# A change to a kernel

A Trainium2 kernel in Tile for eight cores. Each change is traced through the code before it is run; then its result is given, and at the end why.

## The inputs

From the reference program:

~~~python
kernel_name = 'mk_hybrid_d1_jaxref_r8_a6402f'
~~~

The reference program's inputs, by name, type and shape, before any split over the cores:

~~~text
L0_attn_a_x: bfloat16 [16, 512, 128]
L0_attn_a_w_in: bfloat16 [384, 128]
L0_attn_a_b_in: bfloat16 [384]
L0_attn_a_w_out: bfloat16 [128, 128]
L0_attn_a_b_out: bfloat16 [128]
L0_attn_b_Wqkv: bfloat16 [384, 128]
L0_attn_b_Wo: bfloat16 [128, 128]
L0_attn_b_log_xi: bfloat16 [16]
L0_attn_b_pi_gate_logit: bfloat16 [16]
L0_attn_b_e_gate_logit: bfloat16 [16]
L0_ffn_gate_w: bfloat16 [16, 128]
L0_ffn_Wg: bfloat16 [16, 256, 128]
L0_ffn_Wu: bfloat16 [16, 256, 128]
L0_ffn_Wd: bfloat16 [16, 128, 256]
L0_ffn_Ws_g: bfloat16 [256, 128]
L0_ffn_Ws_u: bfloat16 [256, 128]
L0_ffn_Ws_d: bfloat16 [128, 256]
~~~

## The kernel

This version passes the check below.

~~~python
import math
import numpy as np
import concourse.bass as bass
import concourse.tile as tile
from concourse import mybir
F32 = mybir.dt.float32
BF = mybir.dt.bfloat16
HF = mybir.dt.float16
I32 = mybir.dt.int32
AF = mybir.ActivationFunctionType
OP = mybir.AluOpType
AX = mybir.AxisListType
NB = 2
H = 16
RS8 = 1.0 / math.sqrt(8.0)
NEG = -30000.0
BOUND = 60.0
MAGIC = 12582912.0
def input_shard_spec():
    return {"L0_attn_a_x": (("core_a", "core_b", "hbm"), None, None)}
def _consts():
    p = np.arange(128)
    ident = np.eye(128, dtype=np.float32)
    tri = (p[:, None] <= p[None, :]).astype(np.float32)
    ones = np.ones((128, 128), np.float32)
    mk = np.where(p[:, None] > p[None, :], NEG, 0.0).astype(np.float32)
    q64 = np.arange(64)
    mka = np.where((p[:, None] % 64) > q64[None, :], NEG, 0.0)
    mqa = np.where(q64[None, :] > (p[:, None] % 64), NEG, 0.0)
    iota1 = np.broadcast_to((np.arange(64) + 1.0)[None, :], (128, 64))
    ind = np.zeros((128, 512), np.float32)
    ind[0, 0::4] = 1.0
    cb = np.concatenate([ident, tri, ones, mk, mk.T, mka, mqa, iota1, ind], axis=1)
    tok = (np.arange(4)[None, :] * 128 + p[:, None]).astype(np.float32)
    kfrac = np.arange(0, 8, 2, dtype=np.float32) / np.float32(8)
    invf = (np.float32(math.pi) ** (np.float32(1.0) - kfrac)).astype(np.float32)
    th1 = (tok[:, :, None] * invf[None, None, :]).astype(np.float32)
    posc = tok - 256.0
    cf = np.concatenate([ident, th1.reshape(128, 16), posc, np.full((128, 4), -0.5, np.float32), ones], axis=1)
    return cb.astype(np.float16), cf.astype(np.float32)
def kernel(tc, ins, outs):
    nc = tc.nc
    V, A, G, T, S = nc.vector, nc.scalar, nc.gpsimd, nc.tensor, nc.sync
    out = outs[0]
    cb_np, cf_np = _consts()
    cb_d = nc.inline_tensor(cb_np, name="cbf")
    cf_d = nc.inline_tensor(cf_np, name="cfp")
    from contextlib import ExitStack
    es = ExitStack()
    with es:
        cp = es.enter_context(tc.tile_pool(name="cp", bufs=1))
        wp = es.enter_context(tc.tile_pool(name="wp", bufs=2))
        pp = es.enter_context(tc.tile_pool(name="pp", bufs=2, space=bass.MemoryType.PSUM))
        def PW(name="W"):
            return pp.tile([128, 512], F32, name="pw", tag="W", bufs=2)
        def PWB():
            return pp.tile([128, 1024], HF, name="pwb", tag="W", bufs=2)
        def PSB():
            return pp.tile([128, 2048], HF, name="psb", tag="S", bufs=3)
        def both(g0, g1, lead):
            for _ in range(lead):
                next(g0)
                yield
            live = [g0, g1]
            while live:
                for g in list(live):
                    try:
                        next(g)
                        yield
                    except StopIteration:
                        live.remove(g)
        def PS2():
            return pp.tile([128, 2, 512], F32, name="ps2", tag="S", bufs=3)
        def after(inst, dep):
            cls = mybir.DependencyClass.NoSync if inst.ins.engine == dep.ins.engine else mybir.DependencyClass.Sync
            tc.add_manual_dep(inst.ins, dep.ins.name, mybir.DependencyInfo(cls, mybir.DependencyReason.DATA),
                              reason="order")
            return inst
        mark = {}
        PX = ins["L0_attn_a_x"]
        xs_all = cp.tile([128, NB, 128], BF, name="xs")
        S.dma_start(out=xs_all[:], in_=PX[:, :, :].rearrange("b (p r) d -> p b r d", r=4)[:, :, 0, :])
        xs = [xs_all[:, b:b + 1, :] for b in range(NB)]
        cf = cp.tile([128, cf_np.shape[1]], F32, name="cf")
        S.dma_start(out=cf[:], in_=cf_d[:, :])
        winT = cp.tile([128, 1, 384], BF, name="winT")
        S.dma_start_transpose(out=winT[:], in_=ins["L0_attn_a_w_in"][:, :])
        binb = cp.tile([128, 384], BF, name="binb")
        S.dma_start(out=binb[:], in_=ins["L0_attn_a_b_in"][:].unsqueeze(0).to_broadcast([128, 384]))
        cb = cp.tile([128, cb_np.shape[1]], HF, name="cb")
        S.dma_start(out=cb[:], in_=cb_d[:, :])
        gv = cp.tile([128, 3, 16], BF, name="gv")
        for i, nm in enumerate(["L0_attn_b_pi_gate_logit", "L0_attn_b_e_gate_logit", "L0_attn_b_log_xi"]):
            S.dma_start(out=gv[:, i, :], in_=ins[nm][:].unsqueeze(0).to_broadcast([128, 16]))
        woaT = cp.tile([128, 1, 128], BF, name="woaT")
        S.dma_start_transpose(out=woaT[:], in_=ins["L0_attn_a_w_out"][:, :])
        bout = cp.tile([1, 128], BF, name="bout")
        S.dma_start(out=bout[:], in_=ins["L0_attn_a_b_out"][:].unsqueeze(0))
        xb_all = cp.tile([128, NB, 4, 128], BF, name="xb")
        S.dma_start(out=xb_all[:], in_=PX[:, :, :].rearrange("b (j p) d -> p b j d", p=128))
        xb = [xb_all[:, b] for b in range(NB)]
        gwT = cp.tile([128, 1, 16], BF, name="gwT")
        S.dma_start_transpose(out=gwT[:], in_=ins["L0_ffn_gate_w"][:, :])
        wqkvT = cp.tile([128, 1, 384], BF, name="wqkvT")
        S.dma_start_transpose(out=wqkvT[:], in_=ins["L0_attn_b_Wqkv"][:, :])
        wobT = cp.tile([128, 1, 128], BF, name="wobT")
        S.dma_start_transpose(out=wobT[:], in_=ins["L0_attn_b_Wo"][:, :])
        wsg = cp.tile([128, 1, 256], BF, name="wsg")
        S.dma_start_transpose(out=wsg[:], in_=ins["L0_ffn_Ws_g"][:, :])
        wsu = cp.tile([128, 1, 256], BF, name="wsu")
        S.dma_start_transpose(out=wsu[:], in_=ins["L0_ffn_Ws_u"][:, :])
        wsd = cp.tile([128, 2, 128], BF, name="wsd")
        S.dma_start_transpose(out=wsd[:], in_=ins["L0_ffn_Ws_d"][:, :])
        wgT = cp.tile([128, 1, 4096], BF, name="wgT")
        S.dma_start_transpose(out=wgT[:], in_=ins["L0_ffn_Wg"][:, :, :].rearrange("e f d -> (e f) d"))
        wuT = cp.tile([128, 1, 4096], BF, name="wuT")
        S.dma_start_transpose(out=wuT[:], in_=ins["L0_ffn_Wu"][:, :, :].rearrange("e f d -> (e f) d"))
        wdT = cp.tile([128, 2, 2048], BF, name="wdT")
        S.dma_start_transpose(out=wdT[:], in_=ins["L0_ffn_Wd"][:, :, :].rearrange("e d f -> (e d) f"))
        o = 0
        def take(w):
            nonlocal o
            r = cb[:, o:o + w]
            o += w
            return r
        ident = take(128)
        tri = take(128)
        ones = take(128)
        mk_kq = take(128)
        mk_qk = take(128)
        mka = take(64)
        mqa = take(64)
        iota1 = take(64).rearrange("p (s t) -> p s t", t=2).unsqueeze(1).to_broadcast([128, 16, 32, 2])
        ind = take(512)
        identf = cf[:, 0:128]
        th1 = cf[:, 128:144].rearrange("p (j f) -> p j f", f=4)
        posc = cf[:, 144:148]
        mhalf = cf[:, 148:152]
        onesf = cf[:, 152:280]
        zeros = cp.tile([1, 288], HF, name="zeros")
        G.memset(zeros[:], 0.0)
        QK, VA = [], []
        for b in range(NB):
            t = cp.tile([128, 4, 2, 16, 32], HF, name=f"QK{b}")
            QK.append(t)
            v = cp.tile([128, 4, 16, 9], HF, name=f"VA{b}")
            VA.append(v)
        win32 = cp.tile([128, 384], F32, name="win32")
        G.tensor_copy(win32[:], winT[:, 0, :])
        def layernorm(x, nb, outb, out32=None, act=()):
            st = wp.tile([128, 4, 6], F32, name="st")
            mv = wp.tile([128, 4, 2], F32, name="mv")
            for j in range(nb):
                V.bn_stats(st[:, j, :], x[:, j, :])
            for j in range(nb):
                V.bn_aggr(mv[:, j, :], st[:, j, :])
            ve = wp.tile([128, 4], F32, name="ve")
            V.tensor_scalar(ve[:, 0:nb], mv[:, 0:nb, 1], 1e-5, None, op0=OP.add)
            rs = wp.tile([128, 4], F32, name="rs")
            G.tensor_tensor(rs[:, 0:nb], ve[:, 0:nb], mhalf[:, 0:nb], op=OP.pow)
            dst = out32 if out32 is not None else outb
            if act:
                nm = wp.tile([128, 4], F32, name="lnm")
                V.scalar_tensor_tensor(nm[:, 0:nb], mv[:, 0:nb, 0], -1.0, rs[:, 0:nb], op0=OP.mult, op1=OP.mult)
            for j in range(nb):
                if j in act:
                    A.activation(out=dst[:, j, :], in_=x[:, j, :], func=AF.Identity, scale=rs[:, j:j + 1],
                                 bias=nm[:, j:j + 1])
                else:
                    V.tensor_scalar(dst[:, j, :], x[:, j, :], mv[:, j, 0:1], rs[:, j:j + 1],
                                    op0=OP.subtract, op1=OP.mult)
            if out32 is not None and outb is not None:
                G.tensor_copy(outb[:, 0:nb, :], out32[:, 0:nb, :])
        def attn_a(b):
            xn = wp.tile([128, 1, 128], F32, name="xna")
            layernorm(xs[b], 1, None, xn)
            pt = PW()
            T.transpose(pt[:, 0:128], xn[:, 0, :], identf)
            yield
            xnT = wp.tile([128, 128], F32, name="xnaT")
            V.tensor_copy(xnT[:], pt[:, 0:128])
            pq = PW()
            T.matmul(pq[:, 0:384], xnT[:], win32[:], start=True, stop=True)
            yield
            qkv = wp.tile([128, 48, 8], F32, name="qkva")
            V.tensor_tensor(qkv[:].rearrange("p h d -> p (h d)"), pq[:, 0:384], binb[:], op=OP.add)
            qk = wp.tile([128, 32, 32], HF, name="qka")
            V.memset(qk[:].rearrange("p h r -> p (h r)"), 0.0)
            G.memset(qk[:, 16:32, 24:25], 1.0)
            V.tensor_copy(qk[:, :, 0:8], qkv[:, 0:32, :])
            V.tensor_tensor(qk[:, 0:16, 8:16], qkv[:, 0:16, :], qk[:, 0:16, 0:8], op=OP.subtract)
            V.tensor_tensor(qk[:, 16:32, 16:24], qkv[:, 16:32, :], qk[:, 16:32, 0:8], op=OP.subtract)
            G.tensor_copy(qk[:, 0:16, 16:24], qk[:, 0:16, 0:8])
            G.tensor_copy(qk[:, 16:32, 8:16], qk[:, 16:32, 0:8])
            va = wp.tile([128, 16, 17], HF, name="vaa")
            G.memset(va[:, :, 16:17], 1.0)
            V.tensor_copy(va[:, :, 0:8], qkv[:, 32:48, :])
            V.tensor_tensor(va[:, :, 8:16], qkv[:, 32:48, :], va[:, :, 0:8], op=OP.subtract)
            yield
            ptq = PWB()
            for g in range(8):
                T.transpose(ptq[:, 128 * g:128 * g + 128], qk[:, 4 * g:4 * g + 4, :], ident)
            qkT = wp.tile([128, 8, 128], HF, name="qkaT")
            mark["qkT"] = V.tensor_copy(qkT[:], ptq[:].rearrange("p (a b) -> p a b", b=128))
            def QT(h, sg_):
                return qkT[32 * (h % 4):32 * (h % 4) + 24, h // 4, 64 * sg_:64 * sg_ + 64]
            def KT(h, sg_):
                return qkT[32 * (h % 4):32 * (h % 4) + 24, 4 + h // 4, 64 * sg_:64 * sg_ + 64]
            mx = wp.tile([128, 4, 4], F32, name="mxa")
            for t2 in range(2):
                yield
                s1 = PS2()
                s1v = s1[:, :, 0:256].rearrange("p a (g k) -> p a g k", k=64)
                for g in range(4):
                    for a in range(2):
                        h = 4 * g + 2 * t2 + a
                        for sg_ in range(2):
                            T.matmul(s1v[64 * sg_:64 * sg_ + 64, a, g, :], QT(h, sg_), KT(h, sg_), start=(g == 0),
                                     stop=False, skip_group_check=True)
                for a in range(2):
                    T.matmul(s1v[:, a], ident, mqa.unsqueeze(1).to_broadcast([128, 4, 64]), start=False, stop=True,
                             skip_group_check=True)
                V.tensor_reduce(out=mx[:, 2 * t2:2 * t2 + 2, :], in_=s1v, axis=AX.X, op=OP.max)
            V.tensor_scalar(qk[:, 0:16, 24].rearrange("p (g a) -> p a g", a=4), mx[:], -1.0, None, op0=OP.mult)
            yield
            ptq2 = PWB()
            for g in range(4):
                T.transpose(ptq2[:, 128 * g:128 * g + 128], qk[:, 4 * g:4 * g + 4, :], ident)
            qT2 = wp.tile([128, 4, 128], HF, name="qaT2")
            V.tensor_copy(qT2[:], ptq2[:, 0:512].rearrange("p (a b) -> p a b", b=128))
            pT = wp.tile([128, 4, 4, 64], HF, name="pTa")
            for t2 in range(2):
                yield
                s2 = PS2()
                s2v = s2[:, :, 0:256].rearrange("p a (g k) -> p a g k", k=64)
                for g in range(4):
                    for a in range(2):
                        r0 = 32 * (2 * t2 + a)
                        for sg_ in range(2):
                            sl = slice(64 * sg_, 64 * sg_ + 64)
                            T.matmul(s2v[sl, a, g, :], qkT[r0:r0 + 25, 4 + g, sl], qT2[r0:r0 + 25, g, sl],
                                     start=(g == 0), stop=False, skip_group_check=True)
                for a in range(2):
                    T.matmul(s2v[:, a], ident, mka.unsqueeze(1).to_broadcast([128, 4, 64]), start=False, stop=True,
                             skip_group_check=True)
                mark["pTa"] = A.activation(out=pT[:, 2 * t2:2 * t2 + 2], in_=s2v, func=AF.Exp, scale=RS8)
            yield
            po = PW()
            pov = po[:, 0:272].rearrange("p (h d) -> p h d", d=17)
            for h in range(H):
                for sg_ in range(2):
                    sl = slice(64 * sg_, 64 * sg_ + 64)
                    T.matmul(pov[sl, h, :], pT[sl, h % 4, h // 4, :], va[sl, h, :], start=True, stop=True,
                             skip_group_check=True)
            rc = wp.tile([128, 16], F32, name="rca")
            mark["pv"] = V.reciprocal(rc[:], pov[:, :, 16])
            ol = wp.tile([128, 16, 8], F32, name="ola")
            V.tensor_copy(ol[:], pov[:, :, 8:16])
            on = wp.tile([128, 16, 8], F32, name="ona")
            V.tensor_tensor(on[:], pov[:, :, 0:8], ol[:], op=OP.add)
            V.tensor_tensor(on[:], on[:], rc[:].unsqueeze(2).to_broadcast([128, 16, 8]), op=OP.mult)
            yield
            pot = PW()
            T.transpose(pot[:, 0:128], on[:].rearrange("p h d -> p (h d)"), identf)
            oT = wp.tile([128, 2, 128, 4], HF, name="oTa")
            V.memset(oT[:].rearrange("p a s r -> p (a s r)"), 0.0)
            V.tensor_copy(oT[:, 0, :, 0], pot[:, 0:128])
            V.tensor_tensor(oT[:, 1, :, 0], pot[:, 0:128], oT[:, 0, :, 0], op=OP.subtract)
            oTf = oT[:].rearrange("p a s r -> p a (s r)")
            pr = PW()
            for j in range(4):
                js = slice(128 * j, 128 * j + 128)
                T.matmul(pr[:, js], oTf[:, 0, js], woaT[:, 0, :], start=True, stop=False)
                T.matmul(pr[:, js], oTf[:, 1, js], woaT[:, 0, :], start=False, stop=False)
                T.matmul(pr[:, js], ind[0:1, js], bout[:], start=False, stop=True)
            y = wp.tile([128, 4, 128], F32, name="x1", tag=f"x1_{b}", bufs=1)
            V.tensor_tensor(y[:], pr[:].rearrange("p (j d) -> p j d", d=128), xb[b], op=OP.add)
            x1[b] = y
        def head_tiles():
            hd = {"sc": wp.tile([128, 2, 4, 16], F32, name="sc", bufs=1),
                  "scb": wp.tile([128, 2, 4, 16], HF, name="scb", bufs=1)}
            for b in range(NB):
                hd["hb", b] = wp.tile([128, 4, 128], HF, name="hb")
                hd["hT", b] = wp.tile([128, 512], HF, name="hT")
            return hd
        def head(b, x, hd):
            h32 = wp.tile([128, 4, 128], F32, name="h32", bufs=2)
            layernorm(x, 4, hd["hb", b], h32, act=(2, 3))
            yield
            pt = PW()
            for j in range(4):
                T.transpose(pt[:, 128 * j:128 * j + 128], h32[:, j, :], identf)
            hT32 = wp.tile([128, 512], F32, name="hT32", bufs=1)
            A.copy(hT32[:], pt[:])
            V.tensor_copy(hd["hT", b][:], pt[:])
            yield
            pl = PW()
            lg = pl[:, 0:64].rearrange("p (j e) -> p j e", e=16)
            for j in range(4):
                T.matmul(lg[:, j, :], hT32[:, 128 * j:128 * j + 128], gw32[:], start=True, stop=True,
                         skip_group_check=True)
            yield
            mx = wp.tile([128, 4], F32, name="mxg")
            V.tensor_reduce(out=mx[:], in_=lg, axis=AX.X, op=OP.max)
            lm = wp.tile([128, 4, 16], F32, name="lm")
            V.tensor_tensor(lm[:], lg, mx[:].unsqueeze(2).to_broadcast([128, 4, 16]), op=OP.subtract)
            ex = wp.tile([128, 4, 16], F32, name="ex")
            hd["exi"] = A.activation(out=ex[:], in_=lm[:], func=AF.Exp)
            yield
            sm = wp.tile([128, 4], F32, name="smg")
            V.tensor_reduce(out=sm[:], in_=ex[:], axis=AX.X, op=OP.add)
            rc = wp.tile([128, 4], F32, name="rcg")
            V.reciprocal(rc[:], sm[:])
            sl = slice(2 * b, 2 * b + 2)
            V.tensor_tensor(hd["sc"][:, :, sl, :], ex[:].rearrange("p (q r) e -> p r q e", r=2),
                            rc[:].rearrange("p (q r) -> p r q", r=2).unsqueeze(3).to_broadcast([128, 2, 2, 16]),
                            op=OP.mult)
            mark["soft"] = G.tensor_copy(hd["scb"][:, :, sl, :], hd["sc"][:, :, sl, :])
        def ffn(xin, li, hd, ys=None):
            x16, hs, xg, wsl, selT, sel, eo = [{} for _ in range(7)]
            hT = [hd["hT", b] for b in range(NB)]
            hb = [hd["hb", b] for b in range(NB)]
            sc, scb, exi = hd["sc"], hd["scb"], hd["exi"]
            if li == 1:
                for b in range(NB):
                    x16[b] = wp.tile([128, 4, 128], HF, name="x16")
                    after(G.tensor_copy(x16[b][:], xin[b][:]), mark["soft"])
            ps = PW()
            for par in range(2):
                sct = T.transpose(ps[0:64, 128 * par:128 * par + 128], sc[:, par].rearrange("p a e -> p (a e)"), identf)
            scT = wp.tile([64, 256], F32, name="scT", bufs=1)
            V.tensor_copy(scT[:], ps[0:64, 0:256])
            top = wp.tile([64, 64], F32, name="top", bufs=1)
            wk = wp.tile([64, 256], F32, name="wk", bufs=1)
            def shared(b, f):
                gu = PS2()
                after(T.matmul(gu[:, 0, :], wsg[:, 0, 128 * f:128 * f + 128], hT[b][:], start=True, stop=True), sct)
                T.matmul(gu[:, 1, :], wsu[:, 0, 128 * f:128 * f + 128], hT[b][:], start=True, stop=True)
                gl = wp.tile([128, 512], HF, name="gls")
                after(A.activation(out=gl[:], in_=gu[:, 0, :], func=AF.Gelu), exi)
                if f == 0:
                    hs[b] = wp.tile([128, 2, 512], HF, name="hs")
                V.tensor_tensor(hs[b][:, f, :], gl[:], gu[:, 1, :], op=OP.mult)
            cur = scT
            for r in range(8):
                V.max(top[:, 8 * r:8 * r + 8], cur[:])
                if r < 7:
                    V.match_replace(wk[:], top[:, 8 * r:8 * r + 8], cur[:], -1e30)
                    cur = wk
                if r % 2 == 0:
                    shared(r // 4, (r // 2) % 2)
                yield
            tsw = wp.tile([64, 64], F32, name="tsw", bufs=1)
            V.stream_shuffle(tsw[:], top[:], [(i + 16) % 32 for i in range(32)])
            tm = wp.tile([64, 64], F32, name="tm", bufs=1)
            V.tensor_tensor(tm[:], top[:], tsw[:, ::-1], op=OP.max)
            thr = wp.tile([64, 1], F32, name="thr")
            V.tensor_reduce(out=thr[:], in_=tm[:], axis=AX.X, op=OP.min)
            msk = wp.tile([64, 256], HF, name="msk", bufs=1)
            V.tensor_scalar(msk[:], scT[:], thr[:], None, op0=OP.is_ge)
            yield
            pm = PWB()
            for par in range(2):
                T.transpose(pm[:, 64 * par:64 * par + 64], msk[:, 128 * par:128 * par + 128], ident[0:64, 0:64])
            mt = wp.tile([128, 4, 2, 16], HF, name="mt")
            V.tensor_copy(mt[:].rearrange("p q r e -> p r q e"),
                          pm[:, 0:128].rearrange("p (r q e) -> p r q e", r=2, e=16))
            mtv = mt[:].rearrange("p (b a) r e -> p b (a r) e", b=2)
            pc = PW()
            pos = pc[:, 0:128].rearrange("p (b j e) -> p b j e", b=2, e=16)
            for i in range(3):
                T.matmul(pos[:, :, i + 1:4, :], ones, mtv[:, :, i:i + 1, :].to_broadcast([128, 2, 3 - i, 16]),
                         start=(i == 0), stop=False, skip_group_check=True)
            T.matmul(pc[:, 0:128], tri, mt[:].rearrange("p q r e -> p (q r e)"), start=False, stop=True,
                     skip_group_check=True)
            pmk = wp.tile([128, 8, 16, 2], HF, name="pmk", bufs=1)
            V.tensor_tensor(pmk[:], pc[:, 0:128].rearrange("p (j e) -> p j e", e=16).unsqueeze(3)
                            .to_broadcast([128, 8, 16, 2]),
                            mt[:].rearrange("p q r e -> p (q r) e").unsqueeze(3).to_broadcast([128, 8, 16, 2]),
                            op=OP.mult)
            yield
            for b in range(NB):
                sel[b] = wp.tile([128, 4, 16, 64], HF, name="sel")
                selT[b] = wp.tile([128, 8, 512], HF, name="selT")
                for j in range(4):
                    V.tensor_tensor(sel[b][:, j].rearrange("p e (s t) -> p e s t", t=2), iota1,
                                      pmk[:, 4 * b + j].unsqueeze(2).to_broadcast([128, 16, 32, 2]), op=OP.is_equal)
                    S.dma_start_transpose(out=selT[b][:, :, 128 * j:128 * j + 128],
                                          in_=sel[b][:, j].rearrange("p e s -> p (e s)"))
                    yield
            for b in range(NB):
                sf = sel[b][:].rearrange("p j e s -> p j (e s)")
                xg[b] = wp.tile([128, 16, 64], HF, name="xg")
                pg2 = PS2()
                for n in range(2):
                    pg = pg2[:, n, :]
                    for j in range(4):
                        T.matmul(pg, hb[b][:, j, :], sf[:, j, 512 * n:512 * n + 512], start=(j == 0), stop=(j == 3))
                    A.copy(xg[b][:, 8 * n:8 * n + 8, :].rearrange("p e s -> p (e s)"), pg)
                    yield
                pwt = PW()
                wv = pwt[:, 0:16].rearrange("p (q e) -> p q e", e=2)
                for q in range(8):
                    for j in range(4):
                        T.matmul(wv[:, q, :], sf[:, j, 128 * q:128 * q + 128],
                                 scb[:, j % 2, 2 * b + j // 2, 2 * q:2 * q + 2], start=(j == 0), stop=(j == 3),
                                 skip_group_check=True)
                wsl[b] = wp.tile([128, 8], F32, name="wsl")
                V.tensor_copy(wsl[b][0:64, :], wv[0:64, :, 0])
                V.tensor_copy(wsl[b][64:128, :], wv[64:128, :, 1])
                yield
            mark["selT"] = selT
            bk = [ffn_back(b, xin[b], li, None if ys is None else ys[b], x16, hs[b], xg[b], wsl[b], selT[b])
                  for b in range(NB)]
            yield from both(bk[0], bk[1], 5 if li == 1 else 1)
        def ffn_back(b, x, li, y, x16, hs, xg, wsl, selT):
            if li == 1:
                x16 = x16[b]
            eo = wp.tile([128, 8, 128], HF, name="eo")
            for e4 in range(4):
                yield
                gu = PS2()
                g4 = gu[:, 0, :].rearrange("p (e f s) -> p e f s", f=2, s=64)
                u4 = gu[:, 1, :].rearrange("p (e f s) -> p e f s", f=2, s=64)
                for ee in range(4):
                    e = 4 * e4 + ee
                    for f in range(2):
                        c0 = e * 256 + f * 128
                        T.matmul(g4[:, ee, f, :], wgT[:, 0, c0:c0 + 128], xg[:, e, :], start=True, stop=True,
                                 skip_group_check=True)
                        T.matmul(u4[:, ee, f, :], wuT[:, 0, c0:c0 + 128], xg[:, e, :], start=True, stop=True,
                                 skip_group_check=True)
                gl = wp.tile([128, 512], HF, name="gle")
                A.activation(out=gl[:], in_=gu[:, 0, :], func=AF.Gelu)
                he = wp.tile([128, 4, 2, 64], HF, name="he")
                V.tensor_tensor(he[:].rearrange("p e f s -> p (e f s)"), gl[:], gu[:, 1, :], op=OP.mult)
                pe_ = PW()
                for ee in range(4):
                    e = 4 * e4 + ee
                    sl = slice(64 * (ee % 2), 64 * (ee % 2) + 64)
                    for f in range(2):
                        T.matmul(pe_[sl, 128 * (ee // 2):128 * (ee // 2) + 128], he[:, ee, f, :],
                                 wdT[:, f, 128 * e:128 * e + 128], start=(f == 0), stop=(f == 1),
                                 skip_group_check=True)
                V.tensor_tensor(eo[:, 2 * e4:2 * e4 + 2, :], pe_[:, 0:256].rearrange("p (q d) -> p q d", d=128),
                                wsl[:, 2 * e4:2 * e4 + 2].unsqueeze(2).to_broadcast([128, 2, 128]), op=OP.mult)
            yield
            po = PW()
            for j in range(4):
                js = slice(128 * j, 128 * j + 128)
                tk = js if li == 0 else slice(j, 512, 4)
                if li == 1:
                    for jj in range(4):
                        T.matmul(po[32 * jj:32 * jj + 32, js], ident[:, j:128:4], x16[:, jj, :], start=True, stop=False,
                                 skip_group_check=True)
                for f in range(2):
                    T.matmul(po[:, js], hs[:, f, tk], wsd[:, f, :], start=(f == 0 and li == 0), stop=False,
                             skip_group_check=True)
                for q in range(8):
                    T.matmul(po[:, js], selT[:, q, tk], eo[:, q, :], start=False, stop=(q == 7),
                             skip_group_check=True)
            if li == 0:
                y = wp.tile([128, 4, 128], F32, name="xf", tag=f"xf{li}_{b}", bufs=1)
                V.tensor_tensor(y[:], po[:].rearrange("p (j d) -> p j d", d=128), x[:], op=OP.add)
                x2[b] = y
            else:
                yf = y[:].rearrange("p j d -> p (j d)")
                V.tensor_copy(yf[:, 0:256], po[:, 0:256])
                A.copy(yf[:, 256:512], po[:, 256:512])
        def make_qT(b, qT, c):
            for g2 in range(2):
                ptb = PWB()
                for gg in range(2):
                    for j in range(4):
                        T.transpose(ptb[:, 512 * gg + 128 * j:512 * gg + 128 * j + 128],
                                    QK[b][:, j, c, 8 * g2 + 4 * gg:8 * g2 + 4 * gg + 4, :], ident)
                t = wp.tile([128, 2, 512], HF, name="qkT", tag=f"qkT{c}{g2}")
                V.tensor_copy(t[:].rearrange("p c t -> p (c t)"), ptb[:])
                for gg in range(2):
                    qT[c, 2 * g2 + gg] = t[:, gg, :]
        def attn_b(b, x):
            xn = wp.tile([128, 4, 128], HF, name="xnb", tag="hb")
            layernorm(x, 4, xn)
            pt = PWB()
            for j in range(4):
                T.transpose(pt[:, 128 * j:128 * j + 128], xn[:, j, :], ident)
            yield
            xnT = wp.tile([128, 512], HF, name="xnbT")
            V.tensor_copy(xnT[:], pt[:, 0:512])
            qk, va = QK[b], VA[b]
            n2 = wp.tile([128, 4, 2, 16], F32, name="n2")
            tcv = tcos[:].rearrange("p (j g) -> p j g", j=4)
            tsv = tsin[:].rearrange("p (j g) t -> p j g t", j=4)
            for j in range(4):
                yield
                pq = PW()
                T.matmul(pq[:, 0:384], xnT[:, 128 * j:128 * j + 128], wqkvT[:, 0, :], start=True, stop=True)
                sq = wp.tile([128, 32, 8], F32, name="sq")
                A.activation(out=sq[:].rearrange("p h d -> p (h d)"), in_=pq[:, 0:256], func=AF.Square)
                V.tensor_reduce(out=n2[:, j].rearrange("p c h -> p (c h)"), in_=sq[:], axis=AX.X, op=OP.add)
                t1 = wp.tile([128, 2, 64, 2], F32, name="t1")
                t2 = wp.tile([128, 2, 64, 2], F32, name="t2")
                for c in range(2):
                    pv = pq[:, 128 * c:128 * c + 128].rearrange("p (g t) -> p g t", t=2)
                    V.tensor_tensor(t1[:, c], pv, tcv[:, j, :].unsqueeze(2).to_broadcast([128, 64, 2]), op=OP.mult)
                    V.tensor_tensor(t2[:, c], pv[:, :, ::-1], tsv[:, j], op=OP.mult)
                G.tensor_tensor(qk[:, j, :, :, 0:8],
                                t1[:].rearrange("p c (h f) t -> p c h (f t)", h=16),
                                t2[:].rearrange("p c (h f) t -> p c h (f t)", h=16), op=OP.add)
                A.copy(va[:, j, :, 0:8], pq[:, 256:384].rearrange("p (h d) -> p h d", d=8))
            yield
            qT = {}
            make_qT(b, qT, 1)
            yield
            n1 = wp.tile([128, 16], F32, name="n1")
            V.tensor_reduce(out=n1[:], in_=n2[:, :, 1, :].rearrange("p j h -> p h j"), axis=AX.X, op=OP.max)
            pn = PW()
            T.transpose(pn[0:16, 0:128], n1[:], identf)
            km = wp.tile([16, 1], F32, name="km")
            V.tensor_reduce(out=km[:], in_=pn[0:16, 0:128], axis=AX.X, op=OP.max)
            dg = wp.tile([16, 16], F32, name="dg")
            V.tensor_scalar(dg[:], identf[0:16, 0:16], km[:], None, op0=OP.mult)
            pf = PW()
            T.matmul(pf[:, 0:16], onesf[0:16, :], dg[:], start=True, stop=True)
            qk2 = wp.tile([128, 4, 16], F32, name="qk2")
            V.tensor_tensor(qk2[:], n2[:, :, 0, :], pf[:, 0:16].unsqueeze(1).to_broadcast([128, 4, 16]), op=OP.mult)
            bd = BOUND * math.sqrt(8.0)
            V.tensor_scalar(qk2[:], qk2[:], -0.5 / bd, 0.5 * bd, op0=OP.mult, op1=OP.add)
            V.scalar_tensor_tensor(qk2[:], qk2[:], 0.0, esh[:].unsqueeze(1).to_broadcast([128, 4, 16]),
                                   op0=OP.min, op1=OP.add)
            V.tensor_scalar(qk[:, :, 0, :, 12], qk2[:], -60000.0, None, op0=OP.max)
            yield
            make_qT(b, qT, 0)
            yield "qT"
            on = wp.tile([128, 4, 16, 8], HF, name="onb")
            rmin = wp.tile([128, 2], F32, name="rmin")
            for hf in range(2):
                po = pp.tile([128, 4, 8, 9], F32, name="po", tag="W", bufs=2)
                T.matmul(po[:], zeros[0:1, 0:128], zeros[0:1, 0:288], start=True, stop=False, skip_group_check=True)
                for hp in range(4):
                    for kbs in ((0,), (1,), (2, 3)):
                        yield
                        ps = PS2()
                        offs = {}
                        n = 0
                        for kb in kbs:
                            offs[kb] = n
                            n += 512 - 128 * kb
                        for kb in kbs:
                            c0 = offs[kb]
                            w = 512 - 128 * kb
                            for i in range(2):
                                h = 8 * hf + 2 * hp + i
                                r0 = 32 * (h % 4)
                                T.matmul(ps[:, i, c0:c0 + w], qT[1, h // 4][r0:r0 + 32, 128 * kb:128 * kb + 128],
                                         qT[0, h // 4][r0:r0 + 32, 128 * kb:512], start=True, stop=True,
                                         skip_group_check=True)
                        pT = wp.tile([128, 2, 512], BF, name="pTb", bufs=4)
                        A.activation(out=pT[:, :, 0:n], in_=ps[:, :, 0:n], func=AF.Exp, scale=RS8)
                        if len(kbs) == 1:
                            dg_ = pT[:, :, 0:128]
                            V.tensor_tensor(dg_, dg_, trib[:].unsqueeze(1).to_broadcast([128, 2, 128]), op=OP.mult)
                        else:
                            dg_ = pT[:].rearrange("p i (a c) -> p i a c", a=2)[:, :, :, 0:128]
                            V.tensor_tensor(dg_, dg_, trib[:].unsqueeze(1).unsqueeze(1)
                                            .to_broadcast([128, 2, 2, 128]), op=OP.mult)
                        for i in range(2):
                            h = 8 * hf + 2 * hp + i
                            for kb in kbs:
                                for qb in range(kb, 4):
                                    c0 = offs[kb] + 128 * (qb - kb)
                                    T.matmul(po[:, qb, h % 8, :], pT[:, i, c0:c0 + 128], va[:, kb, h, :],
                                             start=False, stop=(kb == qb), skip_group_check=True)
                V.tensor_reduce(out=rmin[:, hf:hf + 1], in_=po[:, :, :, 8], axis=AX.XY, op=OP.min)
                rc = wp.tile([128, 4, 8], F32, name="rcb")
                V.reciprocal(rc[:], po[:, :, :, 8])
                for j in range(4):
                    V.tensor_tensor(on[:, j, 8 * hf:8 * hf + 8, :], po[:, j, :, 0:8],
                                    rc[:, j, :].unsqueeze(2).to_broadcast([128, 8, 8]), op=OP.mult)
            yield
            V.tensor_scalar(bad[:, 2 * b:2 * b + 2], rmin[:], 1e-27, None, op0=OP.is_lt)
            x3[b] = wp.tile([128, 4, 128], F32, name="x3", tag=f"x1_{b}", bufs=1)
            out_b(b, x, on, x3[b])
        def out_b(b, x, on, y):
            ptb = PWB()
            for j in range(4):
                T.transpose(ptb[:, 128 * j:128 * j + 128], on[:, j].rearrange("p h d -> p (h d)"), ident)
            oT = wp.tile([128, 512], HF, name="oTb")
            V.tensor_copy(oT[:], ptb[:, 0:512])
            pr = PW()
            for j in range(4):
                js = slice(128 * j, 128 * j + 128)
                T.matmul(pr[:, js], oT[:, js], wobT[:, 0, :], start=True, stop=True)
            V.tensor_tensor(y[:], pr[:].rearrange("p (j d) -> p j d", d=128), x[:], op=OP.add)
        def attn_b_slow(b, x, y):
            qT = {}
            make_qT(b, qT, 1)
            make_qT(b, qT, 0)
            va = VA[b]
            on = wp.tile([128, 4, 16, 8], HF, name="onb")
            for h in range(H):
                r0 = 32 * (h % 4)
                st = [PS2(), PS2()]
                sv = [st[0][:, 0, 0:128], st[0][:, 1, 0:256], st[1][:, 0, 0:384], st[1][:, 1, 0:512]]
                mx = wp.tile([128, 4], F32, name="mxs")
                for qb in range(4):
                    nk = 128 * (qb + 1)
                    T.matmul(sv[qb][:, nk - 128:nk], ident, mk_qk, start=True, stop=False, skip_group_check=True)
                    T.matmul(sv[qb], qT[0, h // 4][r0:r0 + 12, 128 * qb:128 * qb + 128],
                             qT[1, h // 4][r0:r0 + 12, 0:nk], start=False, stop=True, skip_group_check=True)
                    V.tensor_reduce(out=mx[:, qb:qb + 1], in_=sv[qb], axis=AX.X, op=OP.max)
                nm = wp.tile([128, 4], F32, name="nms")
                V.tensor_scalar(nm[:], mx[:], -RS8, None, op0=OP.mult)
                po = PW()
                pov = po[:, 0:36].rearrange("p (q d) -> p q d", d=9)
                for qb in range(4):
                    nk = 128 * (qb + 1)
                    pe_ = wp.tile([128, 512], HF, name="pes", tag="gls")
                    A.activation(out=pe_[:, 0:nk], in_=sv[qb], func=AF.Exp, scale=RS8, bias=nm[:, qb:qb + 1])
                    ptb = PWB()
                    for kb in range(qb + 1):
                        T.transpose(ptb[:, 128 * kb:128 * kb + 128], pe_[:, 128 * kb:128 * kb + 128], ident)
                    pts = wp.tile([128, 512], HF, name="pts", tag="gle")
                    A.copy(pts[:, 0:nk], ptb[:, 0:nk])
                    for kb in range(qb + 1):
                        T.matmul(pov[:, qb, :], pts[:, 128 * kb:128 * kb + 128], va[:, kb, h, :],
                                 start=(kb == 0), stop=(kb == qb), skip_group_check=True)
                rc = wp.tile([128, 4], F32, name="rcs")
                V.reciprocal(rc[:], pov[:, :, 8])
                V.tensor_tensor(on[:, :, h, :], pov[:, :, 0:8], rc[:].unsqueeze(2).to_broadcast([128, 4, 8]),
                                op=OP.mult)
            out_b(b, x, on, y)
        def part(g, mark=None):
            for m in g:
                if mark is not None and m == mark:
                    return
                yield
        def drive(*ps):
            live = [[g, 0, n] for g, n in ps]
            while live:
                q = min(live, key=lambda t: t[1] / t[2])
                try:
                    next(q[0])
                    q[1] += 1
                except StopIteration:
                    live.remove(q)
        x1, x2, x3, x4 = [None] * 2, [None] * 2, [None] * 2, [None] * 2
        drive((attn_a(0), 10), (attn_a(1), 10))
        ge = cp.tile([128, 3, 16], F32, name="ge")
        after(A.activation(out=ge[:], in_=gv[:], func=AF.Exp, scale=-1.0), mark["qkT"])
        sg = cp.tile([128, 2, 16], F32, name="sg")
        V.tensor_scalar(sg[:], ge[:, 0:2, :], 1.0, None, op0=OP.add)
        sgr = cp.tile([128, 2, 16], F32, name="sgr")
        V.reciprocal(sgr[:], sg[:])
        cdec = cp.tile([128, 16], F32, name="cdec")
        V.tensor_tensor(cdec[:], sgr[:, 1, :], ge[:, 2, :], op=OP.mult)
        V.tensor_scalar(cdec[:], cdec[:], math.sqrt(8.0), None, op0=OP.mult)
        chi = cp.tile([128, 16], HF, name="chi")
        V.tensor_copy(chi[:], cdec[:])
        clo = cp.tile([128, 16], HF, name="clo")
        V.tensor_tensor(clo[:], cdec[:], chi[:], op=OP.subtract)
        esh = cp.tile([128, 16], F32, name="esh")
        V.tensor_scalar(esh[:], cdec[:], -127.0, 25.0 * math.sqrt(8.0), op0=OP.mult, op1=OP.add)
        V.tensor_scalar(esh[:], esh[:], 0.0, None, op0=OP.min)
        gw32 = cp.tile([128, 16], F32, name="gw32")
        after(G.tensor_copy(gw32[:], gwT[:, 0, :]), mark["qkT"])
        th = cp.tile([128, 4, 16, 4], F32, name="th")
        for j in range(4):
            V.tensor_tensor(th[:, j], th1[:, j, :].unsqueeze(1).to_broadcast([128, 16, 4]),
                            sgr[:, 0, :].unsqueeze(2).to_broadcast([128, 16, 4]), op=OP.mult)
        thf = th[:].rearrange("p j h f -> p (j h f)")
        nn = cp.tile([128, 256], F32, name="nn")
        V.tensor_scalar(nn[:], thf, 1.0 / (2 * math.pi), MAGIC, op0=OP.mult, op1=OP.add)
        V.tensor_scalar(nn[:], nn[:], MAGIC, None, op0=OP.subtract)
        rr = cp.tile([128, 256], F32, name="rr")
        V.scalar_tensor_tensor(rr[:], nn[:], -6.28125, thf, op0=OP.mult, op1=OP.add)
        V.scalar_tensor_tensor(rr[:], nn[:], -(2 * math.pi - 6.28125), rr[:], op0=OP.mult, op1=OP.add)
        V.tensor_scalar(rr[:], rr[:], 3.1415925, -3.1415925, op0=OP.min, op1=OP.max)
        ra = cp.tile([128, 256], F32, name="ra")
        V.scalar_tensor_tensor(ra[:], rr[:], -1.0, rr[:], op0=OP.mult, op1=OP.min)
        V.tensor_scalar(ra[:], ra[:], math.pi / 2, None, op0=OP.add)
        tcos = cp.tile([128, 256], F32, name="tcos")
        after(A.activation(out=tcos[:], in_=ra[:], func=AF.Sin), mark["pTa"])
        tsin = cp.tile([128, 256, 2], F32, name="tsin")
        after(A.activation(out=tsin[:, :, 1], in_=rr[:], func=AF.Sin), mark["pTa"])
        V.tensor_scalar(tsin[:, :, 0], tsin[:, :, 1], -1.0, None, op0=OP.mult)
        def aug(b):
            t = QK[b]
            after(G.memset(t[:].rearrange("p j c h r -> p (j c h r)"), 0.0), mark["soft"])
            G.memset(VA[b][:], 1.0)
            for r, src in ((8, chi), (9, clo)):
                G.tensor_copy(t[:, :, 0, :, r], src[:].unsqueeze(1).to_broadcast([128, 4, 16]))
                G.tensor_scalar(t[:, :, 1, :, r + 2], src[:].unsqueeze(1).to_broadcast([128, 4, 16]), -1.0, None,
                                op0=OP.mult)
                G.tensor_copy(t[:, :, 0, :, r + 2], posc.unsqueeze(2).to_broadcast([128, 4, 16]))
                G.tensor_copy(t[:, :, 1, :, r], posc.unsqueeze(2).to_broadcast([128, 4, 16]))
            G.memset(t[:, :, 1, :, 12], 1.0)
        bad = cp.tile([128, 4], F32, name="bad")
        trib = cp.tile([128, 128], BF, name="trib")
        after(G.tensor_copy(trib[:], tri), mark["pv"])
        for b in range(NB):
            x4[b] = cp.tile([128, 4, 128], BF, name=f"x4_{b}")
        hd0 = head_tiles()
        drive((head(0, x1[0], hd0), 1), (head(1, x1[1], hd0), 1.2))
        for b in range(NB):
            aug(b)
        drive((ffn(x1, 0, hd0), 1))
        b0, b1 = attn_b(0, x2[0]), attn_b(1, x2[1])
        drive((part(b0, "qT"), 8))
        drive((b0, 25), (part(b1, "qT"), 16))
        hd1 = head_tiles()
        drive((b1, 25), (head(0, x3[0], hd1), 12))
        pb = PW()
        T.matmul(pb[0:1, 0:4], onesf[:, 0:1], bad[:], start=True, stop=True)
        fl = wp.tile([1, 1], F32, name="fl")
        V.tensor_reduce(out=fl[:], in_=pb[0:1, 0:4], axis=AX.X, op=OP.add)
        fi = wp.tile([1, 1], I32, name="fi")
        V.tensor_copy(fi[:], fl[:])
        nbad = nc.values_load(fi[0:1, 0:1], engines=(mybir.EngineType.Activation, mybir.EngineType.PE,
                                                     mybir.EngineType.DVE, mybir.EngineType.Pool),
                              min_val=0, max_val=512)
        drive((head(1, x3[1], hd1), 1))
        with tc.If(nbad > 0):
            for b in range(NB):
                attn_b_slow(b, x2[b], x3[b])
                drive((head(b, x3[b], hd1), 1))
        ov = out[:, :, :].rearrange("(r b) (p j) d -> b p r (j d)", b=2, j=4)
        def exchange(b):
            ev = QK[b][:].rearrange("p j c h r -> p (j c h r)").rearrange("p (r f) -> p r f", r=8).bitcast(BF)
            mine = x4[b][:].rearrange("p j d -> p (j d)")
            if b == 0:
                for i in range(NB):
                    G.tensor_copy(QK[i][:, 0, 0, 0, 0:1], mark["selT"][0][:, 0, 384:385])
                    G.tensor_copy(QK[i][:, 0, 0, 0, 0:1], mark["selT"][1][:, 0, 384:385])
            with tc.collective(replica_groups=[list(range(8))], shared_outs=[ev], sems=1) as cc:
                (recv,) = cc.sems
                inc = cc.remote_dma_broadcast_einops(ev, mine, remote_sem=recv, repeat="R p f -> S p R f")
                cc.wait_inc(recv, inc, acquire=[ev])
            for r in range(0, 8, 4):
                S.dma_start(out=ov[b, :, r:r + 4], in_=ev[:, r:r + 4, :])
        drive((ffn(x3, 1, hd1, x4), 1))
        exchange(0)
        exchange(1)
~~~

## The check

Each version is built for the chip and then run in the instruction-level simulator with its race detector on. The run must end, and the outputs must be finite and agree with the reference within bounds. A version can fail by a data race, a semaphore race, a deadlock, NaN or inf, wrong values, a read of memory that it has not written, or a refusal by the build. The simulator fills memory that was never written with NaN and refuses most reads of bytes that still belong to an earlier tile. Tile gives a tile its slot at its first write; tiles of one tag take their slots in the order in which the code first writes them, while other ready work may be reordered; a deadlock over slots is found when the kernel is built.

## Change 1, to the kernel above

~~~diff
--- before.py
+++ after.py
@@ -51,10 +51,14 @@
         cp = es.enter_context(tc.tile_pool(name="cp", bufs=1))
         wp = es.enter_context(tc.tile_pool(name="wp", bufs=2))
         pp = es.enter_context(tc.tile_pool(name="pp", bufs=2, space=bass.MemoryType.PSUM))
+        turn = {"n": 0, "alone": False}
+        def wtag():
+            turn["n"] ^= 1
+            return "W1" if turn["alone"] or turn["n"] else "W0"
         def PW(name="W"):
-            return pp.tile([128, 512], F32, name="pw", tag="W", bufs=2)
+            return pp.tile([128, 512], F32, name="pw", tag=wtag(), bufs=1)
         def PWB():
-            return pp.tile([128, 1024], HF, name="pwb", tag="W", bufs=2)
+            return pp.tile([128, 1024], HF, name="pwb", tag=wtag(), bufs=1)
         def PSB():
             return pp.tile([128, 2048], HF, name="psb", tag="S", bufs=3)
         def both(g0, g1, lead):
@@ -535,7 +539,7 @@
             on = wp.tile([128, 4, 16, 8], HF, name="onb")
             rmin = wp.tile([128, 2], F32, name="rmin")
             for hf in range(2):
-                po = pp.tile([128, 4, 8, 9], F32, name="po", tag="W", bufs=2)
+                po = pp.tile([128, 4, 8, 9], F32, name="po", tag="W0", bufs=1)
                 T.matmul(po[:], zeros[0:1, 0:128], zeros[0:1, 0:288], start=True, stop=False, skip_group_check=True)
                 for hp in range(4):
                     for kbs in ((0,), (1,), (2, 3)):
@@ -707,9 +711,11 @@
         drive((ffn(x1, 0, hd0), 1))
         b0, b1 = attn_b(0, x2[0]), attn_b(1, x2[1])
         drive((part(b0, "qT"), 8))
+        turn["alone"] = True
         drive((b0, 25), (part(b1, "qT"), 16))
         hd1 = head_tiles()
         drive((b1, 25), (head(0, x3[0], hd1), 12))
+        turn["alone"] = False
         pb = PW()
         T.matmul(pb[0:1, 0:4], onesf[:, 0:1], bad[:], start=True, stop=True)
         fl = wp.tile([1, 1], F32, name="fl")
~~~

### Trace

1. The hunks, in diff order.
   - Hunk 1 adds `turn` and `wtag()`. `PW()` and `PWB()` move from tag "W" with `bufs=2` to "W0" or "W1" with `bufs=1`, the tag being chosen at the call.
   - Hunk 2 moves `po` of `attn_b` to tag "W0", `bufs=1`.
   - Hunk 3 sets `turn["alone"] = True` before the two `drive` calls that run attention loops and `False` before `pb = PW()`.

2. PSUM space. A `PW` tile is 512 × 4 = 2048 bytes, a `PWB` tile 1024 × 2 = 2048, and `po` 4·8·9·4 = 1152, padded to one bank. W0 and W1 take one bank each; tag "S" takes 3 × 2 = 6. The total is 8 banks, which the Trainium skill gives as the whole of PSUM. It fits exactly.

3. `wtag()` by hand. `n` starts at 0, so call 1 makes it 1 and returns "W1", call 2 returns "W0", call 3 "W1". With `alone` set, every call returns "W1". With `alone` clear, tile k and tile k+2 always share a tag with one slot, so k+2 cannot be first written until every accessor of k has finished. Earlier, k+2 could also use the slot of k+1. The question is whether any tile k has an accessor that depends on tile k+2.

4. `attn_a`, both batches. `pt` is read by `xnT` before the same chain calls `pq`; `ptq` is read by `qkT` before `ptq2`; `po`, `pot` and `pr` follow in the same way. The other batch's tile may be in between, but its readers depend on their own chain. A reader emitted after a yield is ready work and can be placed. No cycle here.

5. `head` and `ffn`. `pl` is held over a yield, but its readers `mx` and `lm` need only `pl`. `ps`, `pm`, `pc`, `pwt` and `pe_` each reach their reader with no dependence on a later W tile. `po` of `ffn_back` is filled and read with no W call between. This closes by following each reader's operands.

6. The `alone` phase. `po` of `b0` occupies W0 for a whole `hf` trip; its matmuls need `PS2` tiles and `pT`, none of them on W1. Meanwhile `part(b1, "qT")` takes W1 for `pt`, four `pq`, two `ptb`, `pn`, `pf` and two more `ptb`, in sequence: `km` reads `pn` before `dg` feeds `pf`. `b1` stops at "qT", before its own `po`, so W0 never has two claimants at once. The `hf=1` `po` waits for the `rmin`, `rc` and `on` reads of `hf=0`, which do not depend on it. `out_b` uses W1 for `ptb`, then `pr`, in order. The second drive is alike with `head(0, ...)` on W1. No cycle.

7. `attn_b_slow`, traced inside `tc.If(nbad > 0)` after `turn["alone"] = False`. Its instructions are built and scheduled whatever `nbad` is at run time. For head 0: `po = PW()` takes some tag X. The loop `for qb in range(4)` then calls `ptb = PWB()` each trip: `qb=0` gets Y, `qb=1` gets X, `qb=2` Y, `qb=3` X. The starting parity does not matter, because `po` and the `qb=1` `ptb` are two calls apart.

8. The first writes on X. At `qb=0` the transposes write `ptb` in Y, `A.copy(pts...)` reads it, and `T.matmul(pov[:, qb, :], ...)` first writes `po`, which takes X's only slot. At `qb=1` the transpose into `ptb` needs X, so it waits for the release of `po`. That release waits for all accessors of `po`: the matmuls of `qb=1`, `2`, `3`, then `V.reciprocal(rc[:], pov[:, :, 8])` and the `on` multiply. The `qb=1` matmul reads `pts`, copied from the `qb=1` `ptb`. So `ptb` waits for `po` and `po` waits for `ptb`.

9. Could reordering break it? If the `qb=1` `ptb` took X first, `po` could follow, but first writes on a tag keep code order, and `po` is written at `qb=0`. With the former two shared slots, `po` held one and all four `ptb` tiles used the other in turn; that outlet is gone.

10. Weighing. The space fits, and the interleaved fast path closes through independent readers. The cycle in `attn_b_slow` is certain on every schedule and arises during slot allocation, before any simulated access. The forecast is a slot deadlock found when the kernel is built.

Verdict before the run: it deadlocks (chance of passing: 4 in 100).

### Result

The version deadlocked.

~~~text
concourse.bass_interp.DeadlockException: Deadlock detected!
Tile pwb_2396 (needed by I-2397, InstMatmult from kernel.py::626) is waiting for a slot of tag 'W1' of pool 'pp' (bufs=1); all of that tag's slots are held by pw_2386.
Tile ps2_2492 (needed by I-2500, InstMatmult from kernel.py::612) is waiting for a slot of tag 'S' of pool 'pp' (bufs=3); all of that tag's slots are held by ps2_2430, ps2_2431, ps2_2491.
Tile pes_2448 (needed by I-2449, InstActivation from kernel.py::623) is waiting for a slot of tag 'gls' of pool 'wp' (bufs=2); all of that tag's slots are held by pes_2394, pes_2414.
If the tiles on a line above must be live at the same time, raise bufs= for their tag or give some of them another tag.
Core 0, ins I-2398, InstMatmult from kernel.py::626 deadlocked waiting for instruction I-2397, InstMatmult from kernel.py::626 to start in instruction I-2398
Core 0, ins I-2400, InstTensorCopy from kernel.py::628 deadlocked waiting for instruction I-2397, InstMatmult from kernel.py::626 to complete in instruction I-2400
Core 0, ins I-2400, InstTensorCopy from kernel.py::628 deadlocked waiting for instruction I-2398, InstMatmult from kernel.py::626 to complete in instruction I-2400
Core 0, ins I-2401, InstMatmult from kernel.py::630 deadlocked waiting for instruction I-2400, InstTensorCopy from kernel.py::628 to complete in instruction I-2401
Core 0, ins I-2402, InstMatmult from kernel.py::630 deadlocked waiting for instruction I-2400, InstTensorCopy from kernel.py::628 to complete in instruction I-2402
Core 0, ins I-2402, InstMatmult from kernel.py::630 deadlocked waiting for instruction I-2401, InstMatmult from kernel.py::630 to start in instruction I-2402
Core 0, ins I-2410, InstTensorCopy from kernel.py::628 deadlocked waiting for instruction I-2400, InstTensorCopy from kernel.py::628 to start in instruction I-2410
[cut]
~~~

## Trying a fix

Steps 7 and 8 found it. In the message, `pw_2386` is `po` of `attn_b_slow`, holding 'W1', and `pwb_2396` is the `ptb` of `qb=1`, whose two transposes are I-2397 and I-2398. A repair must keep `po` and `ptb` on different tags.

~~~diff
--- before.py
+++ after.py
@@ -616,5 +616,5 @@
                 nm = wp.tile([128, 4], F32, name="nms")
                 V.tensor_scalar(nm[:], mx[:], -RS8, None, op0=OP.mult)
-                po = PW()
+                po = pp.tile([128, 512], F32, name="pw", tag="W0", bufs=1)
                 pov = po[:, 0:36].rearrange("p (q d) -> p q d", d=9)
                 for qb in range(4):
@@ -622,5 +622,5 @@
                     pe_ = wp.tile([128, 512], HF, name="pes", tag="gls")
                     A.activation(out=pe_[:, 0:nk], in_=sv[qb], func=AF.Exp, scale=RS8, bias=nm[:, qb:qb + 1])
-                    ptb = PWB()
+                    ptb = pp.tile([128, 1024], HF, name="pwb", tag="W1", bufs=1)
                     for kb in range(qb + 1):
                         T.transpose(ptb[:, 128 * kb:128 * kb + 128], pe_[:, 128 * kb:128 * kb + 128], ident)
~~~

Each head's `po` now stays on W0 while its four `ptb` tiles pass through W1, each released by its own copy into `pts`. The next head's `po` waits only for finished reads. Tile sizes are unchanged, so PSUM remains at 8 banks. The two calls no longer turn the parity, but `make_qT`, `out_b` and `head` consume their tiles in sequence under either tag. The remaining risk is a cycle elsewhere that the first one hid. Chance of passing: 93 in 100.

The patched version passed the check.

The run confirms that the kernel builds and passes once `po` and `ptb` of `attn_b_slow` have separate tags; the patched version was not run on a chip. The patch cures the fault and gives up alternation only for these two tiles. "A repair must keep `po` and `ptb` on different tags" is too strong: finishing every `ptb` and `pts` copy before the first write of `po` would also break the cycle, if all four `pts` tiles had slots (their tag "gle" has two). The printed lines show no other place to mend.

## Why change 1 failed

The deciding rule is that Tile frees a slot only after every access of its tile, so a tile that is filled across a loop must not share a one-slot tag with a tile that is first written after it and that the loop needs in order to finish filling it. Before the change, the shared tag with `bufs=2` let `po` hold one slot while the `ptb` tiles took turns in the other.

On a chip. The build stops while the instructions are being ordered, so no program exists and nothing reaches a chip.

The trace in hindsight. The forecast was right. Steps 7 to 9 decided it. Step 3 holds as well: in the earlier kernel k+2 could take whichever of the two shared slots was released first, that of k or that of k+1. The bank sum of 1 + 1 + 6 = 8 holds, and the patched version keeps it. The patched version also settles that the fast-path interleaving of steps 4 to 6 builds, since it keeps those lines.

To carry over. When a shared PSUM tag with two slots is split into two one-slot tags chosen by call parity, check each tile that stays live across a loop against the tiles allocated in that loop an even number of calls later, including code under `tc.If`, which is scheduled too.
